# A change to a kernel

A Trainium2 kernel in Tile for eight cores. Each change is traced through the code before it is run; then its result is given, and at the end why.

## The inputs

From the reference program:

~~~python
kernel_name = 'mk_adaln_d1_jaxref_r8_f9d887'
~~~

The reference program's inputs, by name, type and shape, before any split over the cores:

~~~text
L0_attn_x: bfloat16 [4, 1024, 256]
L0_attn_Wq: bfloat16 [256, 256]
L0_attn_Wk: bfloat16 [256, 64]
L0_attn_Wv: bfloat16 [256, 64]
L0_attn_Wout: bfloat16 [256, 256]
L0_ffn_gate_w: bfloat16 [64, 256]
L0_ffn_gate_bias: bfloat16 [64]
L0_ffn_w1: bfloat16 [64, 64, 256]
L0_ffn_w2: bfloat16 [64, 256, 64]
L0_ffn_shared_up: bfloat16 [256, 256]
L0_ffn_shared_down: bfloat16 [256, 256]
L0_c: bfloat16 [4, 256]
L0_wmod: bfloat16 [256, 1536]
~~~

## The kernel

This version passes the check below. Lines that stand in the diff are not repeated here, as marked.

~~~python
# ... lines 1 to 4 stand in the diff
from ml_dtypes import bfloat16 as npbf16
BF = mybir.dt.bfloat16
# ... lines 7 to 13 stand in the diff
        "L0_c": (("core_a", "core_b"), None),
    }
def _consts():
# ... lines 17 to 40 stand in the diff
    x, c_in = ins["L0_attn_x"], ins["L0_c"]
    out = outs[0]
    ident_np, pack_np, cs_np = _consts()
# ... lines 44 to 114 stand in the diff
                wq[:, k, :, :, 0:16],
                wqn[:, k, :].rearrange("p (h g d) -> p g h d", h=4, g=4),
            )
        sce = cp.tile([P, 2], F32, name="sce")
        nc.scalar.activation(sce[:], cT[:], ACT.Exp, scale=-1.0)
        nc.vector.tensor_scalar(sce[:], sce[:], 1.0, None, op0=ALU.add)
# ... lines 121 to 196 stand in the diff
                if k == 0:
# ... lines 198 to 265 stand in the diff
            nc.vector.bn_aggr(mv2[:], st2[:])
            r2s = wk.tile([P, 1], F32, name="r2s", tag="r2s")
            nc.scalar.activation(r2s[:], mv2[:, 1:2], ACT.Ln, bias=eps5[:])
# ... lines 269 to 274 stand in the diff
            x2f = wk.tile([P, 2, 128], F32, name="x2f", tag="x2f")
            for k in range(2):
# ... lines 277 to 291 stand in the diff
            gs = wk.tile([P, 8], F32, name="gs", tag="gs")
            nc.vector.tensor_tensor(gs[:], t8[:, :, 0], t8[:, :, 1], op=ALU.add)
            gm = wk.tile([P, 8], F32, name="gm", tag="gm")
            nc.vector.max(gm[:], gs[:])
            msk = wk.tile([P, 8], F32, name="msk", tag="msk")
            nc.vector.tensor_scalar(msk[:], gs[:], gm[:, 3:4], None, op0=ALU.is_ge)
            nc.vector.tensor_scalar(msk[:], msk[:], -1.0, 1e30, op0=ALU.add, op1=ALU.mult)
            mk = wk.tile([P, 64], F32, name="mk", tag="mk")
# ... lines 300 to 348 stand in the diff
~~~

## The check

Each version is built for the chip and then run in the instruction-level simulator with its race detector on. The run must end, and the outputs must be finite and agree with the reference within bounds. A version can fail by a data race, a semaphore race, a deadlock, NaN or inf, wrong values, a read of memory that it has not written, or a refusal by the build. The simulator fills memory that was never written with NaN and refuses most reads of bytes that still belong to an earlier tile. Tile gives a tile its slot at its first write; tiles of one tag take their slots in the order in which the code first writes them, while other ready work may be reordered; a deadlock over slots is found when the kernel is built.

## Change 1, to the kernel above

~~~diff
--- before.py
+++ after.py
@@ -1,4 +1,5 @@
 import numpy as np
+from contextlib import ExitStack
 import concourse.bass as bass
 import concourse.tile as tile
 from concourse import mybir
@@ -7,7 +8,6 @@
 F32 = mybir.dt.float32
 ACT = mybir.ActivationFunctionType
 ALU = mybir.AluOpType
-AX = mybir.AxisListType
 def input_shard_spec():
     return {
         "L0_attn_x": (("core_a", "core_b"), None, None),
@@ -17,24 +17,25 @@
     ident = np.eye(128, dtype=np.float32)
     rot = np.zeros((128, 128), np.float32)
     sel = np.zeros((128, 128), np.float32)
+    e16 = np.zeros((128, 128), np.float32)
     for kh in range(4):
         o = 32 * kh
         for d in range(8):
             rot[o + d + 8, o + d] = -1.0
             rot[o + d, o + d + 8] = 1.0
-        sel[o + 16, o : o + 32] = 1.0
+        sel[o + 16, kh] = 1.0
+        e16[0, o + 16] = 1.0
     frac = np.arange(0, 16, 2, dtype=np.float32) / np.float32(16)
     ts = np.float32(10000.0) ** frac
     ang = np.arange(1024, dtype=np.float32)[:, None] * (np.float32(1.0) / ts)[None, :]
-    cos = np.zeros((128, 1024), np.float32)
-    sin = np.zeros((128, 1024), np.float32)
+    cs = np.zeros((128, 2, 1024), np.float32)
     for kh in range(4):
         for d in range(16):
-            cos[32 * kh + d] = np.cos(ang[:, d % 8])
-            sin[32 * kh + d] = np.sin(ang[:, d % 8])
-    pack = np.concatenate([ident, rot, sel], axis=1).astype(npbf16)
-    cs = np.stack([cos, sin], axis=1).astype(npbf16)
-    return ident, pack, cs
+            cs[32 * kh + d, 0] = np.cos(ang[:, d % 8])
+            cs[32 * kh + d, 1] = np.sin(ang[:, d % 8])
+    cs2 = np.stack([cs, np.concatenate([cs[:, :, 512:], cs[:, :, :512]], axis=2)], axis=0)
+    pack = np.concatenate([ident, rot, sel, e16], axis=1).astype(npbf16)
+    return ident, pack, cs2.reshape(2 * 128, 2048).astype(npbf16)
 def kernel(tc, ins, outs):
     nc = tc.nc
     P = 128
@@ -44,71 +45,74 @@
     ident32_d = nc.inline_tensor(ident_np, name="ident32")
     pack_d = nc.inline_tensor(pack_np, name="packc")
     cs_d = nc.inline_tensor(cs_np, name="cossin")
-    pid = nc.partition_id()
+    nc.scalar.preload_act_table_set("natural_log_exp_and_others")
+    pid = nc.sync.partition_id()
     half = pid % 2
-    from contextlib import ExitStack
     with ExitStack() as es:
         cp = es.enter_context(tc.tile_pool(name="const", bufs=1))
         wk = es.enter_context(tc.tile_pool(name="work", bufs=2))
         pp = es.enter_context(tc.tile_pool(name="probs", bufs=4))
+        dr = es.enter_context(tc.tile_pool(name="dram", bufs=2, space=bass.MemoryType.DRAM))
         psS = es.enter_context(tc.psum_pool(name="psS", bufs=2))
         psA = es.enter_context(tc.psum_pool(name="psA", bufs=1))
         psH = es.enter_context(tc.psum_pool(name="psH", bufs=1))
         psY = es.enter_context(tc.psum_pool(name="psY", bufs=1))
         psM = es.enter_context(tc.psum_pool(name="psM", bufs=1))
-        xt = cp.tile([P, 8, 256], BF, name="xt")
-        nc.sync.dma_start(out=xt[:, 0:4, :], in_=x[0, bass.ds(half * 512, 512), :].rearrange("(t p) c -> p t c", p=P))
-        nc.sync.dma_start(out=xt[:, 4:8, :], in_=x[0, bass.ds((1 - half) * 512, 512), :].rearrange("(t p) c -> p t c", p=P))
         cT = cp.tile([P, 2], BF, name="cT")
         with nc.allow_non_contiguous_dma(reason="tiny"):
             nc.scalar.dma_start(out=cT[:], in_=c_in[0, :].rearrange("(k p) -> p k", p=P))
         wmod = cp.tile([P, 2, 1536], BF, name="wmod")
-        nc.scalar.dma_start(out=wmod[:], in_=ins["L0_wmod"].rearrange("(k p) m -> p k m", p=P))
-        pack = cp.tile([P, 384], BF, name="pack")
-        nc.sync.dma_start(out=pack[:], in_=pack_d[:, :])
-        ident, rot, sel = pack[:, 0:128], pack[:, 128:256], pack[:, 256:384]
-        ident32 = cp.tile([P, 128], F32, name="ident32")
-        nc.sync.dma_start(out=ident32[:], in_=ident32_d[:, :])
+        wmv = ins["L0_wmod"].rearrange("(k p) m -> p k m", p=P)
+        nc.scalar.dma_start(out=wmod[:, :, 0:512], in_=wmv[:, :, 0:512])
+        xt = cp.tile([P, 8, 256], BF, name="xt")
+        nc.sync.dma_start(out=xt[:, 0:4, :], in_=x[0, bass.ds(half * 512, 512), :].rearrange("(t p) c -> p t c", p=P))
+        nc.sync.dma_start(out=xt[:, 4:8, :], in_=x[0, bass.ds((1 - half) * 512, 512), :].rearrange("(t p) c -> p t c", p=P))
+        pack = cp.tile([P, 512], BF, name="pack")
+        nc.scalar.dma_start(out=pack[:], in_=pack_d[:, :])
+        ident, rot, sel, e16 = (pack[:, 128 * i : 128 * i + 128] for i in range(4))
         wkv = cp.tile([P, 2, 2, 64], BF, name="wkv")
-        nc.sync.dma_start(out=wkv[:, :, 0, :], in_=ins["L0_attn_Wk"].rearrange("(k p) m -> p k m", p=P))
+        nc.scalar.dma_start(out=wkv[:, :, 0, :], in_=ins["L0_attn_Wk"].rearrange("(k p) m -> p k m", p=P))
+        wqn = cp.tile([P, 2, 256], BF, name="wqn")
+        nc.scalar.dma_start(out=wqn[:], in_=ins["L0_attn_Wq"].rearrange("(k p) m -> p k m", p=P))
+        cs = cp.tile([P, 2, 1024], BF, name="cs")
+        nc.sync.dma_start(out=cs[:].rearrange("p a b -> p (a b)"), in_=cs_d[bass.ds(half * 128, 128), :])
         nc.sync.dma_start(out=wkv[:, :, 1, :], in_=ins["L0_attn_Wv"].rearrange("(k p) m -> p k m", p=P))
-        wqn = cp.tile([P, 2, 256], BF, name="wqn")
-        nc.sync.dma_start(out=wqn[:], in_=ins["L0_attn_Wq"].rearrange("(k p) m -> p k m", p=P))
-        cs = cp.tile([P, 2, 1024], BF, name="cs")
-        nc.scalar.dma_start(out=cs[:, :, 0:512], in_=cs_d[:, :, bass.ds(half * 512, 512)])
-        nc.scalar.dma_start(out=cs[:, :, 512:1024], in_=cs_d[:, :, bass.ds((1 - half) * 512, 512)])
+        nc.sync.dma_start(out=wmod[:, :, 512:1536], in_=wmv[:, :, 512:1536])
         wo = cp.tile([P, 4, 256], BF, name="wo")
-        nc.gpsimd.memset(wo[:], 0.0)
+        nc.vector.memset(wo[:], 0.0)
         wo_v = ins["L0_attn_Wout"].rearrange("(kh g d) c -> kh d g c", kh=4, g=4)
         for kh in range(4):
             nc.sync.dma_start(out=wo[32 * kh : 32 * kh + 16, :, :], in_=wo_v[kh])
+        w2n = cp.tile([P, 64, 128], BF, name="w2n")
+        w2v = ins["L0_ffn_w2"].rearrange("e (p t) i -> p e (t i)", t=2)
+        for q in range(4):
+            nc.sync.dma_start(out=w2n[:, 16 * q : 16 * q + 16, :], in_=w2v[:, 16 * q : 16 * q + 16, :])
+        ident32 = cp.tile([P, 128], F32, name="ident32")
+        nc.sync.dma_start(out=ident32[:], in_=ident32_d[:, :])
         bias = cp.tile([P, 64], BF, name="bias")
-        nc.scalar.dma_start(out=bias[:], in_=ins["L0_ffn_gate_bias"][:].partition_broadcast(P))
+        nc.sync.dma_start(out=bias[:], in_=ins["L0_ffn_gate_bias"][:].partition_broadcast(P))
         w1T = cp.tile([P, 2, 34 * 128], BF, name="w1T")
-        w2T = cp.tile([P, 34, 256], BF, name="w2T")
+        w2T = cp.tile([P, 34, 2, 128], BF, name="w2T")
         gwT = cp.tile([P, 2, 64], BF, name="gwT")
+        sdT = cp.tile([P, 2, 256], BF, name="sdT")
         nc.sync.dma_start_transpose(out=gwT[:], in_=ins["L0_ffn_gate_w"][:, :])
         w1f = ins["L0_ffn_w1"].rearrange("e i h -> (e i) h")
         for q in range(4):
             nc.sync.dma_start_transpose(out=w1T[:, :, q * 1024 : (q + 1) * 1024], in_=w1f[q * 1024 : (q + 1) * 1024, :])
         nc.sync.dma_start_transpose(out=w1T[:, :, 4096:4352], in_=ins["L0_ffn_shared_up"][:, :])
-        nc.sync.dma_start_transpose(out=w2T[:, 32:34, :], in_=ins["L0_ffn_shared_down"][:, :])
-        w2n = cp.tile([P, 64, 128], BF, name="w2n")
-        w2v = ins["L0_ffn_w2"].rearrange("e (p t) i -> p e (t i)", t=2)
-        for q in range(4):
-            nc.scalar.dma_start(out=w2n[:, 16 * q : 16 * q + 16, :], in_=w2v[:, 16 * q : 16 * q + 16, :])
-        gw32 = cp.tile([P, 2, 64], F32, name="gw32")
-        nc.gpsimd.tensor_copy(gw32[:], gwT[:])
+        nc.sync.dma_start_transpose(out=sdT[:], in_=ins["L0_ffn_shared_down"][:, :])
         eps5 = cp.tile([P, 1], F32, name="eps5")
         nc.vector.memset(eps5[:], 1e-5)
         eps6 = cp.tile([P, 1], F32, name="eps6")
         nc.vector.memset(eps6[:], 1e-6)
-        ones = cp.tile([P, 128], BF, name="ones")
+        ones = cp.tile([P, 512], BF, name="ones")
         nc.vector.memset(ones[:], 1.0)
         wq = cp.tile([P, 2, 4, 4, 32], BF, name="wq")
-        nc.gpsimd.memset(wq[:], 0.0)
+        nc.vector.memset(wq[:], 0.0)
         wkp = cp.tile([P, 2, 4, 32], BF, name="wkp")
-        nc.gpsimd.memset(wkp[:], 0.0)
+        nc.vector.memset(wkp[:], 0.0)
+        va = cp.tile([P, 8, 4, 32], BF, name="va")
+        nc.gpsimd.memset(va[:], 1.0)
         nc.gpsimd.tensor_copy(wkp[:, :, :, 0:16], wkv[:, :, 0, :].rearrange("p k (h d) -> p k h d", h=4))
         for k in range(2):
             nc.gpsimd.tensor_copy(
@@ -121,76 +125,50 @@
         nc.vector.reciprocal(sce[:], sce[:])
         sc = cp.tile([P, 2], BF, name="sc")
         nc.vector.tensor_tensor(sc[:], sce[:], cT[:], op=ALU.mult)
-        scb = cp.tile([P, 2, 128], BF, name="scb")
-        nc.vector.tensor_copy(scb[:], sc[:].unsqueeze(2).broadcast_to([P, 2, 128]))
-        mps = psM.tile([P, 512], F32, name="mps", tag="m")
-        cols = [0, 1, 2, 3, 6, 7, 8, 9]
-        for j, cb_ in enumerate(cols):
-            for k in range(2):
-                nc.tensor.matmul(mps[:, j : j + 1], lhsT=wmod[:, k, cb_ * 128 : cb_ * 128 + 128], rhs=sc[:, k : k + 1], start=(k == 0), stop=(k == 1))
         modc = cp.tile([P, 8], F32, name="modc")
-        nc.vector.tensor_copy(modc[:], mps[:, 0:8])
-        nc.vector.tensor_scalar(modc[:, 2:4], modc[:, 2:4], 1.0, None, op0=ALU.add)
-        nc.vector.tensor_scalar(modc[:, 6:8], modc[:, 6:8], 1.0, None, op0=ALU.add)
-        gps = psM.tile([P, 512], F32, name="gps", tag="m")
-        for j, base in enumerate((512, 1280)):
-            for k in range(2):
-                nc.tensor.matmul(gps[:, j * 256 : j * 256 + 256], lhsT=scb[:, k, :], rhs=wmod[:, k, base : base + 256], start=(k == 0), stop=(k == 1))
-        gsg = cp.tile([P, 512], F32, name="gsg")
-        nc.vector.tensor_scalar(gsg[:], gps[:], 0.0, 2.0, op0=ALU.is_ge, op1=ALU.mult)
-        nc.vector.tensor_scalar(gsg[:], gsg[:], -1.0, None, op0=ALU.add)
-        gab = cp.tile([P, 512], F32, name="gab")
-        nc.vector.tensor_tensor(gab[:], gps[:], gsg[:], op=ALU.mult)
+        def modcols(lo, cols):
+            mps = psY.tile([P, 4], F32, name="mps", tag="y")
+            for j, cb_ in enumerate(cols):
+                for k in range(2):
+                    nc.tensor.matmul(mps[:, j : j + 1], lhsT=wmod[:, k, cb_ * 128 : cb_ * 128 + 128], rhs=sc[:, k : k + 1], start=(k == 0), stop=(k == 1))
+            nc.vector.tensor_copy(modc[:, lo : lo + 2], mps[:, 0:2])
+            nc.vector.tensor_scalar(modc[:, lo + 2 : lo + 4], mps[:, 2:4], 1.0, None, op0=ALU.add)
+        modcols(0, [0, 1, 2, 3])
         gg = cp.tile([P, 2, 256], F32, name="gg")
-        nc.vector.scalar_tensor_tensor(gg[:].rearrange("p a b -> p (a b)"), gab[:], 0.25, gsg[:], op0=ALU.max, op1=ALU.mult)
         wog = cp.tile([P, 4, 256], BF, name="wog")
-        nc.gpsimd.tensor_tensor(wog[:], wo[:], gg[:, 0:1, :].broadcast_to([P, 4, 256]), op=ALU.mult)
+        def modgates():
+            modcols(4, [6, 7, 8, 9])
+            scb = cp.tile([P, 2, 128], BF, name="scb")
+            nc.vector.tensor_copy(scb[:], sc[:].unsqueeze(2).broadcast_to([P, 2, 128]))
+            gps = psY.tile([P, 512], F32, name="gps", tag="y")
+            for j, base in enumerate((512, 1280)):
+                for k in range(2):
+                    nc.tensor.matmul(gps[:, j * 256 : j * 256 + 256], lhsT=scb[:, k, :], rhs=wmod[:, k, base : base + 256], start=(k == 0), stop=(k == 1))
+            gsg = cp.tile([P, 512], F32, name="gsg")
+            nc.vector.tensor_scalar(gsg[:], gps[:], 0.0, 2.0, op0=ALU.is_ge, op1=ALU.mult)
+            nc.vector.tensor_scalar(gsg[:], gsg[:], -1.0, None, op0=ALU.add)
+            gab = cp.tile([P, 512], F32, name="gab")
+            nc.vector.tensor_tensor(gab[:], gps[:], gsg[:], op=ALU.mult)
+            nc.vector.scalar_tensor_tensor(gg[:].rearrange("p a b -> p (a b)"), gab[:], 0.25, gsg[:], op0=ALU.max, op1=ALU.mult)
+            nc.gpsimd.tensor_tensor(wog[:], wo[:], gg[:, 0:1, :].broadcast_to([P, 4, 256]), op=ALU.mult)
         st = cp.tile([P, 8, 6], F32, name="st")
         mv = cp.tile([P, 8, 2], F32, name="mv")
         rs = cp.tile([P, 8], F32, name="rs")
         xn = cp.tile([P, 8, 256], BF, name="xn")
-        for t in range(8):
-            nc.vector.bn_stats(st[:, t, :], xt[:, t, :])
-            nc.vector.bn_aggr(mv[:, t, :], st[:, t, :])
-            if t % 4 == 3:
-                s = slice(t - 3, t + 1)
-                nc.scalar.activation(rs[:, s], mv[:, s, 1], ACT.Ln, bias=eps5[:])
-                nc.scalar.activation(rs[:, s], rs[:, s], ACT.Exp, scale=-0.5)
-                for u in range(t - 3, t + 1):
-                    nc.vector.tensor_scalar(xn[:, u, :], xt[:, u, :], mv[:, u, 0:1], rs[:, u : u + 1], op0=ALU.subtract, op1=ALU.mult)
         hT = cp.tile([P, 2, 1024], BF, name="hT")
-        kraw = cp.tile([P, 1024], BF, name="kraw")
         kT = cp.tile([P, 1024], BF, name="kT")
-        qraw = cp.tile([P, 4, 512], BF, name="qraw")
-        qT = cp.tile([P, 4, 512], BF, name="qT")
-        va = cp.tile([P, 8, 4, 32], BF, name="va")
-        nc.gpsimd.memset(va[:], 1.0)
-        def ropenorm(raw, dst, n, tok0, dim, nm):
-            sq = wk.tile([P, n, 512], BF, name="sq" + nm, tag="sq" + nm)
-            nc.vector.tensor_tensor(sq[:], raw, raw, op=ALU.mult)
-            ss = psM.tile([P, 512], F32, name="ss" + nm, tag="m")
-            for g in range(n):
-                nc.tensor.matmul(ss[:], lhsT=ones[:], rhs=sq[:, g, :], start=(g == 0), stop=(g == n - 1))
-            ri = wk.tile([P, 512], F32, name="ri" + nm, tag="ri")
-            nc.scalar.activation(ri[:], ss[:], ACT.Ln, scale=1.0 / dim, bias=eps6[:])
-            nc.scalar.activation(ri[:], ri[:], ACT.Exp, scale=-0.5)
-            csr = wk.tile([P, 2, 512], BF, name="csr" + nm, tag="csr")
-            nc.vector.tensor_tensor(csr[:], cs[:, :, tok0 : tok0 + 512], ri[:].unsqueeze(1).broadcast_to([P, 2, 512]), op=ALU.mult)
-            a = wk.tile([P, n, 512], BF, name="a" + nm, tag="a" + nm)
-            b = wk.tile([P, n, 512], BF, name="b" + nm, tag="b" + nm)
-            nc.vector.tensor_tensor(a[:], raw, csr[:, 0:1, :].broadcast_to([P, n, 512]), op=ALU.mult)
-            nc.vector.tensor_tensor(b[:], raw, csr[:, 1:2, :].broadcast_to([P, n, 512]), op=ALU.mult)
-            for g in range(n):
-                r = psH.tile([P, 512], F32, name="rp" + nm, tag="h")
-                nc.tensor.matmul(r[:], lhsT=ident, rhs=a[:, g, :], start=True, stop=False)
-                nc.tensor.matmul(r[:], lhsT=rot, rhs=b[:, g, :], start=False, stop=True)
-                if n == 1:
-                    nc.vector.tensor_copy(dst, r[:])
-                else:
-                    nc.scalar.copy(dst[:, g, :], r[:])
-        for hf in range(2):
+        qT = cp.tile([P, 4, 4, 128], BF, name="qT")
+        def ln_half(hf):
+            s = slice(hf * 4, hf * 4 + 4)
+            for t in range(hf * 4, hf * 4 + 4):
+                nc.vector.bn_stats(st[:, t, :], xt[:, t, :])
+                nc.vector.bn_aggr(mv[:, t, :], st[:, t, :])
+            nc.scalar.activation(rs[:, s], mv[:, s, 1], ACT.Ln, bias=eps5[:])
+            nc.scalar.activation(rs[:, s], rs[:, s], ACT.Exp, scale=-0.5)
+            for u in range(hf * 4, hf * 4 + 4):
+                nc.vector.tensor_scalar(xn[:, u, :], xt[:, u, :], mv[:, u, 0:1], rs[:, u : u + 1], op0=ALU.subtract, op1=ALU.mult)
             for k in range(2):
-                tp = psH.tile([P, 512], BF, name="tp", tag="h") if k else psA.tile([P, 512], BF, name="tp", tag="a")
+                tp = (psH if k else psM).tile([P, 512], BF, name="tp", tag="h" if k else "m")
                 for t in range(4):
                     nc.tensor.transpose(tp[:, t * 128 : t * 128 + 128], xn[:, hf * 4 + t, k * 128 : k * 128 + 128], ident)
                 dst = hT[:, k, hf * 512 : hf * 512 + 512]
@@ -198,68 +176,110 @@
                     nc.vector.tensor_scalar(dst, tp[:], modc[:, 2 + k : 3 + k], modc[:, k : k + 1], op0=ALU.mult, op1=ALU.add)
                 else:
                     nc.scalar.activation(dst, tp[:], ACT.Identity, scale=modc[:, 2 + k : 3 + k], bias=modc[:, k : k + 1])
+        def ropenorm(ps, dst, n, w, tok0, dim, nm, act_evac):
+            raw = wk.tile([P, n, w], BF, name="raw" + nm, tag="raw" + nm)
+            rawf = raw[:].rearrange("p n w -> p (n w)")
+            if act_evac:
+                nc.scalar.copy(rawf, ps)
+            else:
+                nc.vector.tensor_copy(rawf, ps)
+            sq = wk.tile([P, n, w], BF, name="sq" + nm, tag="sq" + nm)
+            nc.gpsimd.tensor_tensor(sq[:], raw[:], raw[:], op=ALU.mult) if nm == "q1" else nc.vector.tensor_tensor(sq[:], raw[:], raw[:], op=ALU.mult)
+            ss = psM.tile([P, w], F32, name="ss" + nm, tag="m")
+            for g in range(n):
+                nc.tensor.matmul(ss[:], lhsT=ones[:, 0:128], rhs=sq[:, g, :], start=(g == 0), stop=(g == n - 1))
+            ri = wk.tile([P, w], F32, name="ri" + nm, tag="ri" + nm)
+            nc.scalar.activation(ri[:], ss[:], ACT.Ln, scale=1.0 / dim, bias=eps6[:])
+            rib = wk.tile([P, w], BF, name="rib" + nm, tag="rib" + nm)
+            nc.scalar.activation(rib[:], ri[:], ACT.Exp, scale=-0.5)
+            csr = wk.tile([P, 2, w], BF, name="csr" + nm, tag="csr" + nm)
+            nc.vector.tensor_tensor(csr[:], cs[:, :, tok0 : tok0 + w], rib[:].unsqueeze(1).broadcast_to([P, 2, w]), op=ALU.mult)
+            a = wk.tile([P, n, w], BF, name="a" + nm, tag="a" + nm)
+            b = wk.tile([P, n, w], BF, name="b" + nm, tag="b" + nm)
+            nc.vector.tensor_tensor(b[:], raw[:], csr[:, 1:2, :].broadcast_to([P, n, w]), op=ALU.mult)
+            nc.vector.tensor_tensor(a[:], raw[:], csr[:, 0:1, :].broadcast_to([P, n, w]), op=ALU.mult)
+            r = psH.tile([P, n * w], F32, name="rp" + nm, tag="h")
+            isk = nm == "k"
+            nc.tensor.matmul(r[:], lhsT=rot, rhs=b[:].rearrange("p n w -> p (n w)"), start=True, stop=not isk)
+            if isk:
+                nc.tensor.matmul(r[:], lhsT=e16, rhs=ones[:, 0 : n * w], start=False, stop=True)
+            nc.vector.tensor_tensor(dst, a[:].rearrange("p n w -> p (n w)"), r[:], op=ALU.add)
+        def kv_half(hf):
             kp = psY.tile([P, 512], F32, name="kp", tag="y")
             for k in range(2):
                 nc.tensor.matmul(kp[:], lhsT=wkp[:, k, :, :].rearrange("p h d -> p (h d)"), rhs=hT[:, k, hf * 512 : hf * 512 + 512], start=(k == 0), stop=(k == 1))
-            nc.scalar.copy(kraw[:, hf * 512 : hf * 512 + 512], kp[:])
-            ropenorm(kraw[:, hf * 512 : hf * 512 + 512].unsqueeze(1), kT[:, hf * 512 : hf * 512 + 512], 1, hf * 512, 64, "k")
-            if hf == 0:
-                for gp in range(2):
-                    qp = psS.tile([P, 2, 512], F32, name="qp", tag="s")
-                    for g2 in range(2):
-                        for k in range(2):
-                            nc.tensor.matmul(qp[:, g2, :], lhsT=wq[:, k, gp * 2 + g2, :, :].rearrange("p h d -> p (h d)"), rhs=hT[:, k, 0:512], start=(k == 0), stop=(k == 1))
-                    nc.scalar.copy(qraw[:, 2 * gp : 2 * gp + 2, :], qp[:])
-                ropenorm(qraw[:], qT, 4, 0, 256, "q")
+            ropenorm(kp[:], kT[:, hf * 512 : hf * 512 + 512], 1, 512, hf * 512, 64, "k", hf == 0)
+        def v_half(hf):
             vp = psM.tile([P, 4, 64], F32, name="vp", tag="m")
             for t in range(4):
                 for k in range(2):
                     nc.tensor.matmul(vp[:, t, :], lhsT=hT[:, k, hf * 512 + t * 128 : hf * 512 + t * 128 + 128], rhs=wkv[:, k, 1, :], start=(k == 0), stop=(k == 1))
             nc.vector.tensor_copy(va[:, hf * 4 : hf * 4 + 4, :, 0:16], vp[:].rearrange("p t (h d) -> p t h d", h=4))
+        def qprep(c):
+            qp = psM.tile([P, 4, 128], F32, name="qp", tag="m")
+            for g in range(4):
+                for k in range(2):
+                    nc.tensor.matmul(qp[:, g, :], lhsT=wq[:, k, g, :, :].rearrange("p h d -> p (h d)"), rhs=hT[:, k, c * 128 : c * 128 + 128], start=(k == 0), stop=(k == 1))
+            ropenorm(qp[:].rearrange("p g t -> p (g t)"), qT[:, c, :, :].rearrange("p g t -> p (g t)"), 4, 128, c * 128, 256, "q", c == 0)
         w2e = w2n[:].rearrange("p (b e) (t i) -> p b e t i", e=2, t=2)
-        for b2 in range(16):
-            tp = psM.tile([P, 2, 2, 128], BF, name="tpw", tag="m")
-            for bb in range(2):
-                for t in range(2):
-                    wsrc = wk.tile([P, 2, 64], BF, name="wsrc", tag="wsrc", bufs=4)
-                    nc.gpsimd.tensor_copy(wsrc[:], w2e[:, b2 * 2 + bb, :, t, :])
-                    nc.tensor.transpose(tp[:, bb, t, :], wsrc[:].rearrange("p e i -> p (e i)"), ident)
-            nc.vector.tensor_copy(
-                w2T[:, b2 * 2 : b2 * 2 + 2, :].rearrange("p b (h t) -> p b t h", t=2), tp[:]
-            )
+        def w2prep():
+            for b2 in range(16):
+                tp = (psY if b2 % 2 else psH).tile([P, 2, 2, 128], BF, name="tpw", tag="y" if b2 % 2 else "h")
+                for bb in range(2):
+                    for t in range(2):
+                        nc.tensor.matmul(tp[:, bb, t, :], lhsT=w2e[:, b2 * 2 + bb, :, t, :], rhs=ident, start=True, stop=True, is_transpose=True)
+                nc.vector.tensor_copy(w2T[:, b2 * 2 : b2 * 2 + 2, :, :], tp[:])
+                yield
+            nc.gpsimd.tensor_copy(w2T[:, 32:34, :, :], sdT[:].rearrange("p b (h t) -> p b t h", t=2))
+            yield
         oall = cp.tile([P, 4, 256], BF, name="oall")
+        every = [cp.tile([P, 8, 256], BF, name=f"every{c}") for c in range(4)]
+        x1s = [None] * 4
         def attention(c):
             av = psA.tile([P, 512], F32, name="av", tag="a")
+            def avmm(kb, pt):
+                for kh in range(4):
+                    nc.tensor.matmul(av[32 * kh : 32 * kh + 32, :], lhsT=va[:, kb, kh, :], rhs=pt[:, kh, :], start=(kb == 0), stop=(kb == 7), tile_position=(0, 32 * kh))
+            prev = None
             for kb in range(8):
                 pt = pp.tile([P, 4, 512], BF, name="pt", tag="pt")
                 for hp in range(2):
                     s = psS.tile([P, 2, 512], F32, name="s", tag="s")
                     for h2 in range(2):
                         o = 32 * (hp * 2 + h2)
-                        nc.tensor.matmul(
-                            s[:, h2, :],
-                            lhsT=kT[o : o + 16, kb * 128 : kb * 128 + 128],
-                            rhs=qT[o : o + 16, :, c * 128 : c * 128 + 128],
-                            start=True, stop=True,
-                        )
+                        nc.tensor.matmul(s[:, h2, :], lhsT=kT[o : o + 17, kb * 128 : kb * 128 + 128], rhs=qT[o : o + 17, c, :, :].rearrange("p g t -> p (g t)"), start=True, stop=True)
                     nc.scalar.activation(pt[:, 2 * hp : 2 * hp + 2, :], s[:], ACT.Exp, scale=0.25)
-                for kh in range(4):
-                    nc.tensor.matmul(av[32 * kh : 32 * kh + 32, :], lhsT=va[:, kb, kh, :], rhs=pt[:, kh, :], start=(kb == 0), stop=(kb == 7), tile_position=(0, 32 * kh))
-            avs = wk.tile([P, 512], BF, name="avs", tag="avs")
-            nc.vector.tensor_copy(avs[:], av[:])
-            dn = psM.tile([P, 512], F32, name="dn", tag="m")
-            nc.tensor.matmul(dn[:], lhsT=sel, rhs=avs[:], start=True, stop=True)
-            rec = wk.tile([P, 512], F32, name="rec", tag="rec")
+                    yield
+                if prev is not None:
+                    avmm(*prev)
+                prev = (kb, pt)
+                yield
+            avmm(*prev)
+            avs = wk.tile([P, 4, 128], BF, name="avs", tag="avs")
+            nc.vector.tensor_copy(avs[:].rearrange("p g t -> p (g t)"), av[:])
+            dn = psM.tile([P, 4, 4], F32, name="dn", tag="m")
+            for g in range(4):
+                nc.tensor.matmul(dn[:, g, :], lhsT=avs[:, g, :], rhs=sel[:, 0:4], start=True, stop=True)
+            rec = wk.tile([P, 4, 4], F32, name="rec", tag="rec")
             nc.vector.reciprocal(rec[:], dn[:])
+            recb = wk.tile([P, 4, 4, 32], BF, name="recb", tag="recb")
+            nc.vector.tensor_copy(recb[:], rec[:].unsqueeze(3).broadcast_to([P, 4, 4, 32]))
+            db = psM.tile([P, 4, 128], F32, name="db", tag="m")
+            for g in range(4):
+                nc.tensor.matmul(db[:, g, :], lhsT=recb[:, g, :, :].rearrange("p a b -> p (a b)"), rhs=ident, start=True, stop=True)
             enc = wk.tile([P, 4, 128], BF, name="enc", tag="enc")
-            nc.vector.tensor_tensor(enc[:].rearrange("p g t -> p (g t)"), avs[:], rec[:], op=ALU.mult)
+            nc.vector.tensor_tensor(enc[:], avs[:], db[:], op=ALU.mult)
             ap = psM.tile([P, 256], F32, name="ap", tag="m")
             for g in range(4):
                 nc.tensor.matmul(ap[:], lhsT=enc[:, g, :], rhs=wog[:, g, :], start=(g == 0), stop=(g == 3))
             x1 = wk.tile([P, 256], F32, name="x1", tag="x1")
             nc.vector.tensor_tensor(x1[:], ap[:], xt[:, c, :], op=ALU.add)
-            return x1
-        def moe(c, x1):
+            x1s[c] = x1
+            yield
+        gw32 = cp.tile([P, 2, 64], F32, name="gw32")
+        def moe(c):
+            last = c == 3
+            x1 = x1s[c]
             st2 = wk.tile([P, 6], F32, name="st2", tag="st2")
             mv2 = wk.tile([P, 2], F32, name="mv2", tag="mv2")
             nc.vector.bn_stats(st2[:], x1[:])
@@ -269,6 +289,7 @@
             nc.scalar.activation(r2s[:], r2s[:], ACT.Exp, scale=-0.5)
             x2 = wk.tile([P, 256], F32, name="x2", tag="x2")
             nc.vector.tensor_scalar(x2[:], x1[:], mv2[:, 0:1], r2s[:], op0=ALU.subtract, op1=ALU.mult)
+            yield
             tp = psM.tile([P, 2, 128], F32, name="tp2", tag="m")
             for k in range(2):
                 nc.tensor.transpose(tp[:, k, :], x2[:, k * 128 : k * 128 + 128], ident32[:])
@@ -277,15 +298,35 @@
                 nc.vector.tensor_scalar(x2f[:, k, :], tp[:, k, :], modc[:, 6 + k : 7 + k], modc[:, 4 + k : 5 + k], op0=ALU.mult, op1=ALU.add)
             x2b = wk.tile([P, 2, 128], BF, name="x2b", tag="x2b")
             nc.vector.tensor_copy(x2b[:], x2f[:])
+            yield
             lg = psM.tile([P, 64], F32, name="lg", tag="m")
             for k in range(2):
                 nc.tensor.matmul(lg[:], lhsT=x2f[:, k, :], rhs=gw32[:, k, :], start=(k == 0), stop=(k == 1))
             scr = wk.tile([P, 64], F32, name="scr", tag="scr")
             nc.scalar.activation(scr[:], lg[:], ACT.Exp, scale=-1.0)
+            def mm1(h, j, blk):
+                for k in range(2):
+                    nc.tensor.matmul(h[:, j, :], lhsT=w1T[:, k, blk * 128 : blk * 128 + 128], rhs=x2b[:, k, :], start=(k == 0), stop=(k == 1))
+            r2q = []
+            if last:
+                for b8 in range(5):
+                    nb = 8 if b8 < 4 else 2
+                    h = psS.tile([P, 8, 128], F32, name="hs", tag="s")
+                    for j in range(nb):
+                        mm1(h, j, b8 * 8 + j)
+                    u = wk.tile([P, 8, 128], BF, name="ul", tag="ul", bufs=5)
+                    nc.scalar.activation(u[:, 0:nb, :], h[:, 0:nb, :], ACT.Relu)
+                    r2 = wk.tile([P, 8, 128], BF, name="r2l", tag="r2l", bufs=5)
+                    if b8 in (0, 2, 4):
+                        nc.gpsimd.tensor_tensor(r2[:, 0:nb, :], u[:, 0:nb, :], u[:, 0:nb, :], op=ALU.mult)
+                    else:
+                        nc.scalar.activation(r2[:, 0:nb, :], u[:, 0:nb, :], ACT.Square)
+                    r2q.append(r2)
             nc.vector.tensor_scalar(scr[:], scr[:], 1.0, None, op0=ALU.add)
             nc.vector.reciprocal(scr[:], scr[:])
             sb = wk.tile([P, 64], F32, name="sb", tag="sb")
             nc.vector.tensor_tensor(sb[:], scr[:], bias[:], op=ALU.add)
+            yield
             t8 = wk.tile([P, 8, 8], F32, name="t8", tag="t8")
             for g in range(8):
                 nc.vector.max(t8[:, g, :], sb[:, g * 8 : g * 8 + 8])
@@ -300,49 +341,130 @@
             nc.vector.tensor_tensor(mk[:].rearrange("p (g e) -> p g e", g=8), sb[:].rearrange("p (g e) -> p g e", g=8), msk[:].unsqueeze(2).broadcast_to([P, 8, 8]), op=ALU.add)
             m8 = wk.tile([P, 8], F32, name="m8", tag="m8")
             nc.vector.max(m8[:], mk[:])
+            yield
             tw = wk.tile([P, 64], F32, name="tw", tag="tw")
             sm = wk.tile([P, 1], F32, name="sm", tag="sm")
             nc.vector.scalar_tensor_tensor(tw[:], mk[:], m8[:, 5:6], scr[:], op0=ALU.is_ge, op1=ALU.mult, accum_out=sm[:])
             nc.vector.tensor_scalar(sm[:], sm[:], 1e-20, 0.4, op0=ALU.add, op1=ALU.mult)
             nc.vector.reciprocal(sm[:], sm[:])
-            wd = wk.tile([P, 64], BF, name="wd", tag="wd")
-            nc.vector.tensor_scalar(wd[:], tw[:], sm[:], None, op0=ALU.mult)
-            y = psY.tile([P, 256], F32, name="y", tag="y")
-            for b4 in range(9):
-                nb = 4 if b4 < 8 else 2
-                h = psH.tile([P, 4, 128], F32, name="h", tag="h")
-                for j in range(nb):
-                    blk = b4 * 4 + j
-                    for k in range(2):
-                        nc.tensor.matmul(h[:, j, :], lhsT=w1T[:, k, blk * 128 : blk * 128 + 128], rhs=x2b[:, k, :], start=(k == 0), stop=(k == 1))
-                r2 = wk.tile([P, 4, 128], BF, name="r2", tag="r2", bufs=3)
-                rl = wk.tile([P, 4, 128], BF, name="rl", tag="rl", bufs=3)
-                nc.vector.tensor_scalar(rl[:, 0:nb, :], h[:, 0:nb, :], 0.0, None, op0=ALU.max)
-                nc.gpsimd.tensor_tensor(r2[:, 0:nb, :], rl[:, 0:nb, :], rl[:, 0:nb, :], op=ALU.mult)
-                if b4 < 8:
-                    wb = psM.tile([P, 4, 128], F32, name="wb", tag="m")
+            wd = wk.tile([P, 2, 32], BF, name="wd", tag="wd")
+            wdv = wd[:].rearrange("p t i -> p i t")
+            y = psY.tile([P, 2, 128], F32, name="y", tag="y")
+            yf = y[:].rearrange("p t h -> p (t h)")
+            def mm2(r2, j, blk):
+                nc.tensor.matmul(yf, lhsT=r2[:, j, :], rhs=w2T[:, blk, :, :].rearrange("p t h -> p (t h)"), start=(blk == 0), stop=(blk == 33))
+            if last:
+                nc.vector.tensor_scalar(wdv, tw[:].rearrange("p (i t) -> p i t", t=2), sm[:], None, op0=ALU.mult)
+                wrep = wk.tile([P, 32, 2, 64], BF, name="wrep", tag="wrep", bufs=1)
+                for q in range(4):
+                    eng = nc.vector if q % 2 == 0 else nc.gpsimd
+                    eng.tensor_copy(wrep[:, 8 * q : 8 * q + 8, :, :], wdv[:, 8 * q : 8 * q + 8, :].unsqueeze(3).broadcast_to([P, 8, 2, 64]))
+                for b4 in range(8):
+                    wb = (psM if b4 % 2 else psH).tile([P, 4, 128], F32, name="wb", tag="m" if b4 % 2 else "h")
                     for j in range(4):
-                        blk = b4 * 4 + j
-                        wrep = wk.tile([P, 2, 64], BF, name="wrep", tag="wrep", bufs=4)
-                        nc.gpsimd.tensor_copy(wrep[:], wd[:, 2 * blk : 2 * blk + 2].unsqueeze(2).broadcast_to([P, 2, 64]))
-                        nc.tensor.matmul(wb[:, j, :], lhsT=wrep[:].rearrange("p a b -> p (a b)"), rhs=ident, start=True, stop=True)
-                    nc.vector.tensor_tensor(r2[:], r2[:], wb[:], op=ALU.mult)
-                for j in range(nb):
-                    blk = b4 * 4 + j
-                    nc.tensor.matmul(y[:], lhsT=r2[:, j, :], rhs=w2T[:, blk, :], start=(blk == 0), stop=(blk == 33))
+                        nc.tensor.matmul(wb[:, j, :], lhsT=wrep[:, b4 * 4 + j, :, :].rearrange("p t i -> p (t i)"), rhs=ident, start=True, stop=True)
+                    r2 = r2q[b4 // 2]
+                    sl = slice((b4 % 2) * 4, (b4 % 2) * 4 + 4)
+                    nc.vector.tensor_tensor(r2[:, sl, :], r2[:, sl, :], wb[:], op=ALU.mult)
+                    for j in range(4):
+                        mm2(r2, (b4 % 2) * 4 + j, b4 * 4 + j)
+                for j in range(2):
+                    mm2(r2q[4], j, 32 + j)
+            else:
+                sw = wk.tile([P, 64], F32, name="sw", tag="sw")
+                nc.vector.tensor_scalar(sw[:], tw[:], sm[:], 1e-18, op0=ALU.mult, op1=ALU.max)
+                nc.scalar.activation(sw[:], sw[:], ACT.Ln)
+                nc.scalar.activation(sw[:], sw[:], ACT.Exp, scale=0.5)
+                nc.vector.scalar_tensor_tensor(wdv, mk[:].rearrange("p (i t) -> p i t", t=2), m8[:, 5:6], sw[:].rearrange("p (i t) -> p i t", t=2), op0=ALU.is_ge, op1=ALU.mult)
+                wtp = psM.tile([64, 128], BF, name="wtp", tag="m")
+                nc.tensor.transpose(wtp[:], wd[:].rearrange("p t i -> p (t i)"), ident)
+                wts = wk.tile([64, 128], BF, name="wts", tag="wts")
+                nc.vector.tensor_copy(wts[:], wtp[:])
+                wdr = dr.tile([64, 128], BF, name="wdr", tag="wdr")
+                nc.sync.dma_start(out=wdr[:], in_=wts[:])
+                sqb = wk.tile([P, 32, 128], BF, name="sqb", tag="sqb")
+                for t in range(2):
+                    nc.sync.dma_start(
+                        out=sqb[64 * t : 64 * t + 64, :, :].rearrange("p i k -> p (i k)"),
+                        in_=wdr[32 * t : 32 * t + 32, :].rearrange("i k -> (i k)").partition_broadcast(64),
+                    )
+                yield
+                pend = []
+                for b4 in [8, 0, 1, 2, 3, 4, 5, 6, 7]:
+                    nb = 4 if b4 < 8 else 2
+                    h = psH.tile([P, 4, 128], F32, name="h", tag="h")
+                    for j in range(nb):
+                        mm1(h, j, b4 * 4 + j)
+                    u = wk.tile([P, 4, 128], BF, name="u", tag="u", bufs=3)
+                    if b4 == 8:
+                        nc.vector.tensor_scalar(u[:, 0:nb, :], h[:, 0:nb, :], 0.0, None, op0=ALU.max)
+                    else:
+                        nc.vector.scalar_tensor_tensor(u[:], h[:], 0.0, sqb[:, b4 * 4 : b4 * 4 + 4, :], op0=ALU.max, op1=ALU.mult)
+                    r2 = wk.tile([P, 4, 128], BF, name="r2", tag="r2", bufs=4)
+                    nc.gpsimd.tensor_tensor(r2[:, 0:nb, :], u[:, 0:nb, :], u[:, 0:nb, :], op=ALU.mult)
+                    pend.append((r2, b4, nb))
+                    yield
+                    if len(pend) > 2:
+                        p2, pb, pn = pend.pop(0)
+                        for j in range(pn):
+                            blk = pb * 4 + j
+                            nc.tensor.matmul(yf, lhsT=p2[:, j, :], rhs=w2T[:, blk, :, :].rearrange("p t h -> p (t h)"), start=(blk == 32), stop=(blk == 31))
+                    yield
+                for p2, pb, pn in pend:
+                    for j in range(pn):
+                        blk = pb * 4 + j
+                        nc.tensor.matmul(yf, lhsT=p2[:, j, :], rhs=w2T[:, blk, :, :].rearrange("p t h -> p (t h)"), start=(blk == 32), stop=(blk == 31))
+                yield
             yo = wk.tile([P, 256], F32, name="yo", tag="yo")
-            nc.vector.tensor_tensor(yo[:], y[:], gg[:, 1, :], op=ALU.mult)
+            nc.vector.tensor_tensor(yo[:].rearrange("p (h t) -> p h t", t=2), y[:].rearrange("p t h -> p h t"), gg[:, 1, :].rearrange("p (h t) -> p h t", t=2), op=ALU.mult)
             nc.vector.tensor_tensor(oall[:, c, :], yo[:], x1[:], op=ALU.add)
-        x1s = {}
-        for c in range(4):
-            x1s[c] = attention(c)
-            if c:
-                moe(c - 1, x1s[c - 1])
-        moe(3, x1s[3])
-        every = cp.tile([P, 8, 4, 256], BF, name="every")
-        with tc.collective(replica_groups=[list(range(8))], shared_outs=[every[:]], sems=1) as cc:
-            (recv,) = cc.sems
-            inc = cc.remote_dma_broadcast_einops(every[:].rearrange("p r t c -> p r (t c)"), oall[:].rearrange("p t c -> p (t c)"), remote_sem=recv, repeat="R p f -> S p R f")
-            cc.wait_inc(recv, inc, acquire=[every[:]])
-        for b in range(4):
-            (nc.sync if b % 2 else nc.scalar).dma_start(out=out[b].rearrange("(r t p) c -> p r t c", p=P, r=2), in_=every[:, 2 * b : 2 * b + 2, :, :])
+            inc = cc.remote_dma_broadcast_einops(every[c][:], oall[:, c, :], remote_sem=cc.sems[c], repeat="R p f -> S p R f")
+            cc.wait_inc(cc.sems[c], inc, acquire=[every[c][:]])
+            for b in range(2):
+                nc.sync.dma_start(
+                    out=out[2 * b : 2 * b + 2].rearrange("b (r t p) c -> t p (b r) c", p=P, r=2)[c],
+                    in_=every[c][:, 4 * b : 4 * b + 4, :],
+                )
+            yield
+        def drain(g):
+            for _ in g:
+                pass
+        def interleave(a, b, ratio=1):
+            done = False
+            acc = 0.0
+            for _ in a:
+                acc += ratio
+                while not done and acc >= 1:
+                    acc -= 1
+                    try:
+                        next(b)
+                    except StopIteration:
+                        done = True
+            if not done:
+                drain(b)
+        ln_half(0)
+        kv_half(0)
+        qprep(0)
+        v_half(0)
+        ln_half(1)
+        kv_half(1)
+        v_half(1)
+        modgates()
+        nc.gpsimd.tensor_copy(gw32[:], gwT[:])
+        def bg0():
+            yield
+            w = w2prep()
+            for i, _ in enumerate(w):
+                if i == 8:
+                    qprep(1)
+                yield
+        with tc.collective(replica_groups=[list(range(8))], shared_outs=[e[:] for e in every], sems=4) as cc:
+            interleave(attention(0), bg0(), 1)
+            for c in range(1, 4):
+                def bg(c=c):
+                    if c < 3:
+                        qprep(c + 1)
+                    yield
+                    yield from moe(c - 1)
+                interleave(attention(c), bg(), 1.2)
+            drain(moe(3))
~~~

### Trace

1. The diff in order.
 - Constants: `cs2` is [2,128,2,1024] reshaped to (256, 2048); `sel` shrinks to four columns; `e16` is new; `pack` has 512 columns.
 - Loads: `partition_id` moves to sync; several loads change queue; `sdT` is new; `w2T` becomes [P,34,2,128].
 - Modulation: `modcols` and `modgates` use tag "y" of `psY`.
 - `ropenorm` takes PSUM input; `qprep(c)` works per 128 tokens; `w2prep` transposes straight from `w2n`.
 - `attention` and `moe` become generators, with new `sqb`, `wdr`, `ul`, `r2l` and a four-column `dn` plus `db`.
 - The collective gets four `every` tiles, four semaphores and a send per chunk inside `moe`.

2. Rotary table. `cs_d[bass.ds(half * 128, 128), :]` reads rows 0-127 or 128-255 of (256, 2048). Block 1 is the swapped concatenation, so for half 1 the first 512 columns hold positions 512-1023. This matches `xt[:, 0:4, :]`, loaded from `half * 512`. Every DMA using `half` is issued on `nc.sync`, the engine that read the id, so no other queue needs the register.

3. Modulation columns. `modcols(0, [0,1,2,3])` fills `modc` 0:2 and 2:4, the latter plus one; it needs `wmod` columns 0-511, the first load. `modcols(4, ...)` fills 4:8 before any `moe`. Readers use 2+k, k, 6+k and 4+k: the same meaning as before.

4. Does the added row 16 change the scores? `e16[0, o+16] = 1` and `rhs=ones` put 1 at `kT` row o+16: raw row 16 is zero because `wkp` and `wq` are zeroed there, and the table row is zero. On the q side `isk` is false, so row o+16 of `qT` is 0. The product 1·0 adds nothing to the 17-row contraction. Starts remain 0, 32, 64, 96.

5. RoPE and PSUM groups. `r` is [P,512] fp32, one bank; the k case starts with `rot` and accumulates `e16`, the q case starts and stops in one matmul. `ss` accumulates g = 0..n-1 alone in its bank. `qp` has four groups in one bank, each finished before the next starts; clearing bits leaves completed data intact, as the Trainium skill's PSUM page states. `dst` equals `a` (SBUF) plus `r` (PSUM): one PSUM input, legal on VectorE.

6. Softmax denominator. `va` is memset to 1 and columns 0:16 are overwritten, so `av` row 32kh+16 is the sum. `dn[tok,g,kh]` selects that row; `recb` repeats it 32 times; `db[:, g, :]` is its transpose by `ident`. Thus `db[32kh+d, g, tok]` is the right reciprocal. Rows 16-31 of `wog` are zero through the `wo` memset, so the surplus rows vanish in `ap`.

7. Expert weights. `w2e[:, b, :, t, :]` is [P,2,64], stationary free size 128, with `is_transpose=True` and bf16 output in contiguous runs of 128. The result is `w2T[(e i), b, t, p]` with h = 2p+t. `sdT` is rearranged to the same order. `y` is [tok, t, h'] and `yo` reads it as `p t h -> p h t`, restoring h. GpSimd touches only SBUF here.

8. Routing for c < 3. `wd` is stored (t, i) with expert 2i+t; `wtp` row 32t+i is that expert. `sqb[64t:64t+64, i, k]` reads `wdr[32t+i, k]`. Block i holds experts 2i and 2i+1 on partition halves 0 and 1, so the factor matches. Squaring relu(h)·sqrt(w) gives w·relu². The 1e-18 floor keeps Ln finite; the mask removes unselected experts. `wdr` is a pool tile, so its write and two reads are tracked.

9. `y` accumulation. Loop order is 8, 0, 1, ..., 7. After the third append the pop is block group 8 (blk 32, start), then 33, 0, ..., 31 (stop). At most three `r2` remain pending against four slots. In the last call the order is 0..31, 32, 33 with start at 0 and stop at 33. Tag "y" has no other tile during this.

10. Slots. PSUM: `psS` 2×2 banks plus four singles gives eight. Tag "m": `dn`, `db`, `ap`, `tp2`, `lg`, `wtp`, `qp`, `ss` are each finished by a reader before the next first write. `prev` delays one `pt` of four. `x1` of c and c+1 fill two slots, and moe(c) ends before attention(c+2). The last call makes five `ul` and five `r2l`, with bufs=5. `hs` has 1024 fp32, two banks, matching tag "s". No circular wait appears.

11. Does PE stall for ever on `sqb`? `u` of b4=0 needs the DMA, which needs `wts`, which needs `wtp`, an earlier PE instruction. The chain only runs backwards.

12. SBUF space. After: constants about 120,200 B; RoPE tiles 29,184; other doubled work tiles about 36,300; `ul` and `r2l` 20,480; `wrep` 8,192; `u` and `r2` 7,168; `pt` 16,384. The sum over tags is about 237,800 B, above about 208 KiB and above 224 KiB (229,376). The same sum for the passing kernel: constants about 124,300, work about 67,800, `pt` 16,384, about 208,500 B, below the about 208 KiB that remain after the descriptor scratch. So with that scratch reserved, a plain sum over tags can be the builder's test, and it would refuse this version. 224 KiB without scratch would refuse this version too. Early RoPE, `w2n`, `xn` and `hT` tiles have their last use before the last call's `wrep` and `r2l` come, but those two have tags of their own. This stays the main doubt.

13. Collective. Each `cc.sems[c]` is used by one send and one wait, so increments of different chunks cannot mix. The outputs read `every[c]` only after `acquire`. All cores run the same order, each send before its wait, so no core waits on a send behind its own wait. Output index 4b..4b+4 is (batch, half), equal to the merged `(b r)` axis. The transposes precede the block by far, and Tile serialises them against remote sends.

14. Forecast. No order, index or value fault followed. The riskiest new accesses are the sends inside `moe`, closed by `cc.wait_inc(cc.sems[c], inc, acquire=[every[c][:]])`; the open risk is SBUF space, which would surface as a build refusal. A pass is the likelier result.

Verdict before the run: it passes the check (chance of passing: 64 in 100).

### Result

The version was refused by the build.

~~~text
AssertionError: matmul: the stationary operand (lhsT) lowers to [[8192, 128], [128, 2], [1, 64]], which must be a [K, M] pattern with exactly one free dimension (got 3 dims including the partition dim); slice or rearrange lhsT so its free dims merge (the compiler back end: "RHS AP can only have one free dimension")
~~~

## Why change 1 failed

Another version passed the same check. Against the failing version (the hunks that bear on the fault; 3 others are left out):

~~~diff
--- before.py
+++ after.py
@@ -221,13 +221,18 @@
                 for k in range(2):
                     nc.tensor.matmul(qp[:, g, :], lhsT=wq[:, k, g, :, :].rearrange("p h d -> p (h d)"), rhs=hT[:, k, c * 128 : c * 128 + 128], start=(k == 0), stop=(k == 1))
             ropenorm(qp[:].rearrange("p g t -> p (g t)"), qT[:, c, :, :].rearrange("p g t -> p (g t)"), 4, 128, c * 128, 256, "q", c == 0)
-        w2e = w2n[:].rearrange("p (b e) (t i) -> p b e t i", e=2, t=2)
+        w2e = [w[:].rearrange("p (b e) (t i) -> p b t e i", e=2, t=2) for w in w2n]
         def w2prep():
             for b2 in range(16):
+                if b2 % 4 == 0:
+                    w2r = wk.tile([P, 8, 2, 2, 64], BF, name="w2r", tag="w2r")
+                    o = 2 * b2 % 16
+                    for t in range(2):
+                        nc.vector.tensor_copy(w2r[:, :, t, :, :], w2e[b2 // 8][:, o : o + 8, t, :, :])
                 tp = (psY if b2 % 2 else psH).tile([P, 2, 2, 128], BF, name="tpw", tag="y" if b2 % 2 else "h")
                 for bb in range(2):
                     for t in range(2):
-                        nc.tensor.matmul(tp[:, bb, t, :], lhsT=w2e[:, b2 * 2 + bb, :, t, :], rhs=ident, start=True, stop=True, is_transpose=True)
+                        nc.tensor.matmul(tp[:, bb, t, :], lhsT=w2r[:, (b2 % 4) * 2 + bb, t, :, :].rearrange("p e i -> p (e i)"), rhs=ident, start=True, stop=True, is_transpose=True)
                 nc.vector.tensor_copy(w2T[:, b2 * 2 : b2 * 2 + 2, :, :], tp[:])
                 yield
             nc.gpsimd.tensor_copy(w2T[:, 32:34, :, :], sdT[:].rearrange("p b (h t) -> p b t h", t=2))
~~~

`w2n` is one tile of [P, 64, 128], so a partition row is 64 × 128 = 8192 elements. `w2e = w2n[:].rearrange("p (b e) (t i) -> p b e t i", e=2, t=2)` splits it, and `w2prep` passes `lhsT=w2e[:, b2 * 2 + bb, :, t, :]`. In that slice e steps 128 with count 2, and i steps 1 with count 64. Two dims merge only if the outer step equals inner count times inner step; 64 × 1 is 64, not 128, because the other t lies between. The pattern is therefore `[[8192, 128], [128, 2], [1, 64]]`, exactly the one in the message: two free dims. The rule, one free dim for the stationary operand, comes from the message.

The passing kernel read the same strided slice, but through `nc.gpsimd.tensor_copy(wsrc[:], w2e[...])`; its transpose then took the packed `wsrc[:].rearrange("p e i -> p (e i)")`. The change dropped that copy.

The repair restores packing. `nc.vector.tensor_copy` fills `w2r` of [P, 8, 2, 2, 64], where e steps 64 over a run of 64, so `.rearrange("p e i -> p (e i)")` yields one dim of 128. That cures the fault: the operand itself becomes legal.

On a chip. The build refuses this version, so no program exists and nothing reaches a chip.

The trace in hindsight. Step 7 reached the line and stopped at the count: "[P,2,64], stationary free size 128". It assumed that 2 × 64 elements make one free run. The printed `w2n` shape and the `t=2` split give steps 128 and 1, which do not merge, and the removed `wsrc` copy marked the place where packing had been done. No step listed what that copy had provided.

The sums of step 12 hold on a recount: the constants come to about 120,200 B after the change and about 124,300 B before, and the totals to about 237,800 B and 208,500 B. So the plain sum of the passing kernel is below about 208 KiB, and that of the changed version is above 229,376, as the step says. Whether space would also have refused this version is not shown, since the message names the matmul. Step 14 forecast a pass and put the risk in the sends and in SBUF space; the refusal came from neither.

To carry over. When a change removes a staging copy before a matmul or transpose, write out the step and count of each free dim of the new `lhsT`: they must merge into one, and a right element count does not show that.
